# A change to a kernel

A Trainium2 kernel in Tile for eight cores. Each change is traced through the code before it is run; then its result is given, and at the end why.

## The inputs

From the reference program:

~~~python
kernel_name = 'mk_recurrent_d1_jaxref_r8_381217'
~~~

The reference program's inputs, by name, type and shape, before any split over the cores:

~~~text
L0_attn_x: bfloat16 [8, 256, 128]
L0_attn_wq: bfloat16 [1024, 128]
L0_attn_w_kv_down: bfloat16 [64, 128]
L0_attn_w_k_up: bfloat16 [1024, 64]
L0_attn_w_v_up: bfloat16 [1024, 64]
L0_attn_wo: bfloat16 [128, 1024]
L0_ffn_gate_w: bfloat16 [128, 8]
L0_ffn_gate_b: bfloat16 [8]
L0_ffn_w1: bfloat16 [8, 128, 512]
L0_ffn_b1: bfloat16 [8, 512]
L0_ffn_w2: bfloat16 [8, 512, 128]
L0_ffn_b2: bfloat16 [8, 128]
~~~

## The kernel

This version passes the check below.

~~~python
import numpy as np
import ml_dtypes
from concourse import mybir, bass
F = mybir.dt.float32
B = mybir.dt.bfloat16
U32 = mybir.dt.uint32
I32 = mybir.dt.int32
A = mybir.ActivationFunctionType
O = mybir.AluOpType
E = 7
QADD = (1, 1)
ORDER = """
fill:t fill:t fill:t fill:t fill:t fill:t fill:t fill:t fill:t fill:t fill:t fill:t fill:t fill:t fill:t fill:t bn1:v
TxT:t bn0:v sgw:t fill:t fill:t ag1:v exT:s fill:t sg:v misc2:g ag0:v fill:t fill:t nmean:v vpe:v lgt:t misc:g fill:t
fill:t lga0:v Twk:t lga1:v pow:g Twd:t fill:t ewk1:v ewk0:s fill:t fill:t lgb1:v ewd:s Twq1:t lgb0:v xn0:v Twq0:t
mx0:v mx1:v xn1:v Txn0:t fill:t ix1:v ewq1:s fill:t ix0:v Txn1:t exn0:v esb:v fill:t lat0:t es:v ewq0:s exn1:v bes:t
onef0:v onef1:v two0:t ees:v lat1:t elat0:s lat2:t qp00:t elat1:s nm0:v elat2:s kp0:t nm1:v nm3:v qe00:s oneh:v kp1:t
xm0:g nm6:v nm4:v qp01:t ke01:s xm6:v two1:t nm5:v qp11:t nm2:v ke10:s xm4:v qp10:t sqk01:g xm2:v ewo1:s L100:t
sqk10:v qe10:s L110:t qe11:v L130:t sqq00:s sqq10:g L161:t ke11:v L1b:t ewo0:s L121:t qs1:v ke00:s L131:t kc1:g L151:t
qe01:s qc1:v L101:t L140:t sqk00:s ks1:v L120:t L150:t sqq01:s wvo0:t qa1:v sqq11:s nrk0:t qs0:v L141:t ks0:g ewvo0:s
wvo1:t nrq1:t sqk11:v ewvo1:s L111:t ka1:v L160:t gelu1:s nrq0:t qc0:v nrk1:t gelu0:s sc112:t chk:v sc113:t sc111:t
kc0:v qa0:g table:s sc110:t m2100:t m2000:t ka0:v chm:t m2101:t m2110:t chi:s m2111:t zero:s m2112:t m2113:t ex111:s
m2001:t ym11:v m2002:t ex112:s dm11:g m2003:t m2102:t ex113:s ym00:v sc000:t dm12:g sc002:t ex110:s sc001:t sc003:t
dm13:v m2103:t ex003:s dm10:g m300:t ym10:v ex000:s m2010:t m2011:t dm03:v m2012:t ex001:s m2013:t dm00:g sc101:t
ex002:s ym01:v sc103:t sc100:t dm01:g sc102:t av00:t ex100:s av03:t dm02:g rec00:v m301:t nrm00:v ex102:s av01:t
av10:t rec03:v rec01:v ex101:s nrm03:v av02:t tra00:t nrm01:v th0:s tra03:t ex103:s rec10:v gg0:v av11:t rec02:v
eat00:s nrm10:v tra01:t eat03:s av12:t rec11:v nrm02:v eat01:s av13:t nrm11:s rec12:v tra02:t nrm12:v woo01:t woo00:t
rec13:v eat02:v woo03:t nrm13:s tra12:t tra11:t eat12:v woo02:t tra10:t eat11:v m310:t fina0:v eat10:v tra13:t finb0:v
m311:t eat13:v woo11:t th1:s woo12:t woo13:t gg1:v woo10:t fina1:v finb1:v
"""
BANK = dict(kv.split("=") for kv in """
warm=7 at00=7 at01=4 at02=4 at03=1 at10=3 at11=4 at12=2 at13=4 av00=5 av01=6 av02=5 av03=1 av10=0 av11=3 av12=2 av13=1
es=3 g=1 good=7 h0=1 h1=7 k00=3 k01=5 k10=1 k11=0 lat=0 lat2=1 norm=3 o0=5 o1=3 q00=2 q01=6 q10=5 q11=2 s000=0 s001=5
s002=6 s003=7 s100=0 s101=3 s102=7 s103=2 s110=4 s111=6 s112=0 s113=2 wd=1 wk=0 wo=4 wq=2 wvo0=6 wvo1=4 xT=0 xn=1 y0=4
y00=1 y01=1 y1=0 y10=3 y11=5
""".split())
def input_shard_spec():
    return {"L0_attn_x": (("core_a", "core_b", "hbm"), None, None)}
def _tables():
    order = np.array([2 * y + c for c in range(2) for y in range(16)])
    inv = 1.0 / 10000.0 ** (np.arange(0, 64, 2, dtype=np.float32) / 64.0)
    fr = (np.arange(256, dtype=np.float32)[:, None] * inv[None, :].astype(np.float32)).T[order]
    cos = np.tile(np.cos(fr), (4, 1))
    sin = np.tile(np.sin(fr), (4, 1))
    return np.concatenate([cos, sin, -sin], axis=1).astype(np.float32)
def kernel(tc, ins, outs):
    nc = tc.nc
    bf = ml_dtypes.bfloat16
    out = outs[0]
    x = ins["L0_attn_x"][0]
    wq, wkd, wku, wvu, wo = (ins["L0_attn_" + n] for n in ("wq", "w_kv_down", "w_k_up", "w_v_up", "wo"))
    gw, gb, w1, b1, w2, b2 = (ins["L0_ffn_" + n] for n in ("gate_w", "gate_b", "w1", "b1", "w2", "b2"))
    trig_d = nc.inline_tensor(_tables().astype(bf), name="trig")
    small = np.zeros((128, 16), np.float32)
    small[:, 0:8] = np.arange(8)[None, :]
    small[0:8, 8] = small[32:40, 8] = np.arange(8)
    small_d = nc.inline_tensor(small, name="small")
    with tc.sbuf_pool(name="sb", bufs=1) as sb, tc.psum_pool(name="pm", bufs=1) as pm, tc.manual_schedule():
        def T(shape, dt, name):
            return sb.tile(shape, dt, name=name)
        R = {}
        def op(name):
            def reg(fn):
                R[name] = fn
                return fn
            return reg
        psum = {}
        def P(name, dt=F):
            if name not in psum:
                psum[name] = pm.tile([128, 512 if dt == F else 1024], dt, name="p_" + name, tag="b" + BANK[name])
            return psum[name]
        def evac(e, dst, src):
            if e == "s":
                nc.scalar.activation(dst, src, A.Copy)
            else:
                nc.vector.tensor_copy(dst, src)
        ones = T([128, 256], B, "ones")
        nc.vector.memset(ones[:], 1.0)
        warm = T([128, 1], F, "warm")
        nc.scalar.activation(warm[:], ones[:, 0:1], A.Gelu)
        ident = T([128, 128], B, "ident")
        nc.gpsimd.affine_select(ident[:], ones[:, 0:128], pattern=[[1, 128]], base=0, channel_multiplier=-1,
                                compare_op=O.is_equal, fill=0.0)
        mhalf = T([128, 2], F, "mhalf")
        nc.gpsimd.memset(mhalf[:], -0.5)
        wvbd = T([128, 8, 128], B, "wvbd")
        nc.vector.memset(wvbd[:], 0.0)
        tri = T([128, 128], B, "tri")
        xt = T([128, 2, 128], B, "xt")
        nc.sync.dma_start(out=xt[:], in_=x.rearrange("(t p) d -> p t d", p=128))
        wku_n = T([128, 4, 2, 64], B, "wku_n")
        nc.scalar.dma_start(out=wku_n[:], in_=wku.rearrange("(i p c) l -> p i c l", i=4, c=2))
        gw_s = T([128, 8], B, "gw_s")
        nc.sync.dma_start(out=gw_s[:], in_=gw[:, :])
        wq_n = T([128, 8, 128], B, "wq_n")
        nc.scalar.dma_start(out=wq_n[:].rearrange("p (i c) d -> p i c d", c=2), in_=wq.rearrange("(i p c) d -> p i c d", i=4, c=2))
        wkd_n = T([64, 128], B, "wkd_n")
        nc.sync.dma_start(out=wkd_n[:], in_=wkd[:, :])
        gb_s = T([128, 8], B, "gb_s")
        nc.gpsimd.dma_start(out=gb_s[:], in_=gb.rearrange("(o e) -> o e", o=1).broadcast_to([128, 8]))
        small_s = T([128, 16], F, "small_s")
        nc.gpsimd.dma_start(out=small_s[:], in_=small_d[:, :])
        trig = T([128, 3, 256], B, "trig")
        nc.sync.dma_start(out=trig[:], in_=trig_d[:, :].rearrange("p (a t) -> p a t", a=3))
        wo_n = T([128, 8, 128], B, "wo_n")
        nc.sync.dma_start(out=wo_n[:], in_=wo.rearrange("o (c d) -> o c d", d=128))
        w1_s = [T([128, n, 512], B, f"w1_{o}") for o, n in ((0, 2), (2, 3), (5, 2))]
        for w, (o, n) in zip(w1_s, ((0, 2), (2, 3), (5, 2))):
            nc.sync.dma_start(out=w[:], in_=w1[1 + o:1 + o + n].rearrange("e d h -> d e h"))
        b1_s = T([40, 512], B, "b1_s")
        for r in (0, 32):
            nc.gpsimd.dma_start(out=b1_s[r:r + 8, :], in_=b1[:, :])
        wv4 = wvu.rearrange("(c two d) l -> two d c l", two=2, d=64)
        nc.sync.dma_start(out=wvbd[0:64, :, 0:64], in_=wv4[0])
        nc.sync.dma_start(out=wvbd[64:128, :, 64:128], in_=wv4[1])
        b2_s = T([8, 128], B, "b2_s")
        nc.sync.dma_start(out=b2_s[:], in_=b2[:, :])
        w2_s = [T([128, n, 4, 128], B, f"w2_{o}") for o, n in ((0, 4), (4, 3))]
        for w, (o, n) in zip(w2_s, ((0, 4), (4, 3))):
            nc.sync.dma_start(out=w[:], in_=w2[1 + o:1 + o + n].rearrange("e (p c) d -> p e c d", c=4))
        iota8 = small_s[:, 0:8]
        iotap = small_s[0:40, 8:9]
        lat1 = T([128, 2, 65], B, "lat1")
        pw = P("warm")
        @op("fill")
        def _(e):
            nc.tensor.matmul(pw[:, 0:128], lhsT=ones[:, 0:128], rhs=ones[:, 0:128], start=True, stop=True)
        st = T([128, 2, 6], F, "st")
        mv = T([128, 2, 2], F, "mv")
        rstd = T([128, 2], F, "rstd")
        vpe = T([128, 2], F, "vpe")
        nmean = T([128, 2], F, "nmean")
        xT = T([128, 2, 128], B, "xT")
        xn = T([128, 2, 128], B, "xn")
        xnT = T([128, 2, 128], B, "xnT")
        xnT2 = xnT[:].rearrange("p a b -> p (a b)")
        sg = T([128, 8], F, "sg")
        lg0 = T([128, 2, 8], F, "lg0")
        lg = T([128, 2, 8], F, "lg")
        latT = T([128, 2, 128], B, "latT")
        for t in range(2):
            op(f"bn{t}")(lambda e, t=t: nc.vector.bn_stats(st[:, t, :], xt[:, t, :]))
            op(f"ag{t}")(lambda e, t=t: nc.vector.bn_aggr(mv[:, t, :], st[:, t, :]))
            op(f"xn{t}")(lambda e, t=t: nc.vector.tensor_scalar(xn[:, t, :], xt[:, t, :], mv[:, t, 0:1], rstd[:, t:t + 1], op0=O.subtract, op1=O.mult))
            op(f"Txn{t}")(lambda e, t=t: nc.tensor.transpose(P("xn", B)[:, t * 128:(t + 1) * 128], xn[:, t, :], ident[:]))
            op(f"exn{t}")(lambda e, t=t: evac(e, xnT[:, t, :], P("xn", B)[:, t * 128:(t + 1) * 128]))
            op(f"lat{t}")(lambda e, t=t: nc.tensor.matmul(P("lat")[:, t * 128:(t + 1) * 128], lhsT=wdT[:], rhs=xnT[:, t, :], start=True, stop=True))
            op(f"elat{t}")(lambda e, t=t: evac(e, latT[:, t, :], P("lat")[:, t * 128:(t + 1) * 128]))
            op(f"lga{t}")(lambda e, t=t: nc.vector.scalar_tensor_tensor(lg0[:, t, :], sg[:], nmean[:, t:t + 1], P("g")[:, t * 8:t * 8 + 8], op0=O.mult, op1=O.add))
            op(f"lgb{t}")(lambda e, t=t: nc.vector.scalar_tensor_tensor(lg[:, t, :], lg0[:, t, :], rstd[:, t:t + 1], gb_s[:], op0=O.mult, op1=O.add))
        op("vpe")(lambda e: nc.vector.tensor_scalar(vpe[:], mv[:, :, 1], 1e-5, None, op0=O.add))
        op("pow")(lambda e: nc.gpsimd.tensor_tensor(rstd[:], vpe[:], mhalf[:], op=O.pow))
        op("nmean")(lambda e: nc.vector.tensor_scalar(nmean[:], mv[:, :, 0], -1.0, None, op0=O.mult))
        @op("misc")
        def _(e):
            nc.gpsimd.memset(lat1[:], 1.0)
            nc.gpsimd.affine_select(tri[:], ones[:, 0:128], pattern=[[1, 128]], base=0, channel_multiplier=-1,
                                    compare_op=O.is_ge, fill=0.0)
        @op("TxT")
        def _(e):
            for t in range(2):
                nc.tensor.transpose(P("xT", B)[:, t * 128:(t + 1) * 128], xt[:, t, :], ident[:])
        op("exT")(lambda e: evac(e, xT[:].rearrange("p a b -> p (a b)"), P("xT", B)[:, 0:256]))
        op("sgw")(lambda e: nc.tensor.matmul(P("g")[:, 16:24], lhsT=ones[:, 0:128], rhs=gw_s[:], start=True, stop=True))
        @op("lgt")
        def _(e):
            for t in range(2):
                nc.tensor.matmul(P("g")[:, t * 8:t * 8 + 8], lhsT=xT[:, t, :], rhs=gw_s[:], start=True, stop=True)
        op("sg")(lambda e: nc.vector.tensor_copy(sg[:], P("g")[:, 16:24]))
        wkT = [T([128, 2, 4, 2, 16], B, f"wkT{a}") for a in range(2)]
        wqT = [T([128, 4, 4, 2, 16], B, f"wqT{a}") for a in range(2)]
        wdT = T([128, 128], B, "wdT")
        op("Twd")(lambda e: nc.tensor.transpose(P("wd", B)[:, 0:64], wkd_n[:], ident[0:64, 0:64]))
        op("ewd")(lambda e: evac(e, wdT[:].rearrange("p (n l) -> p n l", n=2), P("wd", B)[:, 0:64].unsqueeze(1).to_broadcast([128, 2, 64])))
        @op("Twk")
        def _(e):
            for i in range(4):
                for c in range(2):
                    for h in range(2):
                        r = slice(64 * h, 64 * h + 64)
                        nc.tensor.transpose(P("wk", B)[r, (2 * i + c) * 64:(2 * i + c + 1) * 64], wku_n[r, i, c], ident[r, r])
        for a in range(2):
            @op(f"ewk{a}")
            def _(e, a=a):
                for c in range(2):
                    evac(e, wkT[a][:, :, :, c], P("wk", B)[:, 0:512].rearrange("d (i c h a y) -> d c a h i y", i=4, c=2, h=2, a=2)[:, c, a])
        for n, w, dst, rows in (("wq", wq_n, wqT, 128),):
            def Tw(e, n, w, rows, hh):
                for c in range(4 * hh, 4 * hh + 4):
                    nc.tensor.transpose(P(n, B)[0:rows, c * 128:(c + 1) * 128], w[:, c, :], ident[:])
            def ew(e, n, dst, rows, a):
                v = P(n, B)[0:rows, :].rearrange("d (i c g a y) -> d g a i c y", i=4, c=2, g=4, a=2)
                for c in range(2):
                    evac(e, dst[a][:, :, :, c], v[:, :, a, :, c])
            for hh in range(2):
                op(f"T{n}{hh}")(lambda e, n=n, w=w, rows=rows, hh=hh: Tw(e, n, w, rows, hh))
            for a in range(2):
                op(f"e{n}{a}")(lambda e, n=n, dst=dst, rows=rows, a=a: ew(e, n, dst, rows, a))
        @op("lat2")
        def _(e):
            for t in range(2):
                nc.tensor.matmul(P("lat2")[:, t * 64:(t + 1) * 64], lhsT=xnT[:, t, :], rhs=wdT[:, 0:64], start=True, stop=True)
        op("elat2")(lambda e: evac(e, lat1[:, :, 0:64], P("lat2")[:, 0:128].rearrange("p (t l) -> p t l", t=2)))
        mx = T([128, 2, 8], F, "mx")
        ix = T([128, 2, 8], U32, "ix")
        es = T([128, 2], F, "es")
        esb = T([128, 2], B, "esb")
        onef = T([128, 2, 8], F, "onef")
        esbc = T([128, 256], B, "esbc")
        xmT = T([128, E, 256], B, "xmT")
        nmask = T([128, E, 256], B, "nmask")
        onehT = T([40, 2, 128], B, "onehT")
        onehT2 = onehT[:].rearrange("p a b -> p (a b)")
        for t in range(2):
            op(f"mx{t}")(lambda e, t=t: nc.vector.max(mx[:, t, :], lg[:, t, :]))
            op(f"ix{t}")(lambda e, t=t: nc.vector.max_index(ix[:, t, :], mx[:, t, :], lg[:, t, :]))
            op(f"onef{t}")(lambda e, t=t: nc.vector.tensor_scalar(onef[:, t, :], iota8, es[:, t:t + 1], None, op0=O.is_equal))
        op("esb")(lambda e: nc.vector.tensor_tensor(esb[:], ix[:, :, 0], ix[:, :, 1], op=O.max))
        op("es")(lambda e: nc.vector.tensor_copy(es[:], esb[:]))
        @op("bes")
        def _(e):
            for t in range(2):
                nc.tensor.matmul(P("es")[:, t * 128:(t + 1) * 128], lhsT=esb[:, t:t + 1].to_broadcast([128, 128]), rhs=ident[:], start=True, stop=True)
        op("ees")(lambda e: evac(e, esbc[:], P("es")[:, 0:256]))
        op("oneh")(lambda e: nc.vector.tensor_scalar(onehT2, esbc[0:40, :], iotap, None, op0=O.is_equal))
        eng = {"v": nc.vector, "g": nc.gpsimd}
        for x_ in range(E):
            op(f"nm{x_}")(lambda e, x_=x_: nc.vector.tensor_scalar(nmask[:, x_], esbc[:], float(x_ + 1), None, op0=O.is_equal))
        for o_, n_ in ((0, 2), (2, 2), (4, 2), (6, 1)):
            op(f"xm{o_}")(lambda e, o_=o_, n_=n_: eng[e].tensor_tensor(
                xmT[:, o_:o_ + n_, :], nmask[:, o_:o_ + n_, :], xnT2.unsqueeze(1).to_broadcast([128, n_, 256]), op=O.mult))
        qr, kr, qc, qs, kc, ks, kk, qq = ([T([128, 4, 2, 128], B, f"{n}{t}") for t in range(2)]
                                      for n in ("qr", "kr", "qc", "qs", "kc", "ks", "kk", "qq"))
        for n, w, src, r, c, s in (("q", wqT, xnT, qr, qc, qs), ("k", wkT, latT, kr, kc, ks)):
            for t in range(2):
                for gg in range(2):
                    def kproj(e, t=t):
                        for g2 in range(2):
                            for a in range(2):
                                for h in range(2):
                                    nc.tensor.matmul(P(f"k{t}{h}")[:, (g2 * 2 + a) * 128:(g2 * 2 + a + 1) * 128],
                                                     lhsT=wkT[a][64 * h:64 * h + 64, g2].rearrange("d i c y -> d (i c y)"),
                                                     rhs=latT[64 * h:64 * h + 64, t, :], start=True, stop=True, tile_position=(64 * h, 0))
                    def proj(e, n=n, w=w, src=src, t=t, gg=gg):
                        p = P(f"{n}{t}{gg}")
                        for g2 in range(2):
                            for a in range(2):
                                nc.tensor.matmul(p[:, (g2 * 2 + a) * 128:(g2 * 2 + a + 1) * 128],
                                                 lhsT=w[a][:, gg * 2 + g2].rearrange("d i c y -> d (i c y)"), rhs=src[:, t, :], start=True, stop=True)
                    def pev(e, n=n, r=r, t=t, gg=gg):
                        evac(e, r[t][:, 2 * gg:2 * gg + 2].rearrange("p g a t -> p (g a t)"), P(f"{n}{t}{gg}")[:])
                    if n == "q":
                        op(f"qp{t}{gg}")(proj)
                    elif gg == 0:
                        op(f"kp{t}")(kproj)
                    op(f"{n}e{t}{gg}")(pev)
                def rc(e, r=r, c=c, t=t):
                    cosb = trig[:, 0, t * 128:(t + 1) * 128]
                    eng[e].tensor_tensor(c[t][:].rearrange("p g a t -> p (g a) t"), r[t][:].rearrange("p g a t -> p (g a) t"),
                                         cosb.unsqueeze(1).to_broadcast([128, 8, 128]), op=O.mult)
                def rs(e, r=r, s=s, t=t):
                    sinb = trig[:, 1:3, t * 128:(t + 1) * 128]
                    eng[e].tensor_tensor(s[t][:, :, ::-1], r[t][:], sinb.unsqueeze(1).to_broadcast([128, 4, 2, 128]), op=O.mult)
                def ad(e, s=s, c=c, o=kk if n == "k" else qq, t=t):
                    eng[e].tensor_tensor(*(v[t][:].rearrange("p g a t -> p (g a t)") for v in (o, c, s)), op=O.add)
                op(f"{n}c{t}")(rc)
                op(f"{n}s{t}")(rs)
                op(f"{n}a{t}")(ad)
        w1v = [w[:].rearrange("d e (p c) -> d e c p", c=4) for w in w1_s]
        w1e = [w1v[0][:, 0], w1v[0][:, 1], w1v[1][:, 0], w1v[1][:, 1], w1v[1][:, 2], w1v[2][:, 0], w1v[2][:, 1]]
        b1v = b1_s[:].rearrange("e (p c) -> e c p", c=4)
        hT = T([128, 4, 256], B, "hT")
        done1 = [0, 0]
        for hh in range(2):
            def l1b(e):
                for j in range(2):
                    for h in range(2):
                        r = slice(32 * h, 32 * h + 8)
                        nc.tensor.matmul(P(f"h{h}")[:, j * 256:(j + 1) * 256], lhsT=b1v[r, 2 * h + j, :], rhs=onehT2[r],
                                         start=(done1[h] == 0 and j == 0), stop=(done1[h] == E and j == 1), tile_position=(32 * h, 0))
                for h in range(2):
                    done1[h] += 1
            op("L1b")(l1b)
            def l1(e, x_, hh):
                for j, c in enumerate((2 * hh, 2 * hh + 1)):
                    nc.tensor.matmul(P(f"h{hh}")[:, j * 256:(j + 1) * 256], lhsT=w1e[x_][:, c, :],
                                     rhs=xmT[:, x_],
                                     start=(done1[hh] == 0 and j == 0), stop=(done1[hh] == E and j == 1))
                done1[hh] += 1
            for x_ in range(E):
                op(f"L1{x_}{hh}")(lambda e, x_=x_, hh=hh: l1(e, x_, hh))
            op(f"gelu{hh}")(lambda e, hh=hh: nc.scalar.activation(hT[:, 2 * hh:2 * hh + 2, :].rearrange("p c t -> p (c t)"), P(f"h{hh}")[:], A.Gelu))
        op("table")(lambda e: nc.scalar.activation(warm[:], ones[:, 0:1], A.Exp))
        sq = {(n, t): T([128, 4, 2, 128], B, f"sq{n}{t}") for n in "qk" for t in range(2)}
        okn = T([128, 1], F, "okn")
        okj = T([128, 64], B, "okj")
        goodi = T([1, 1], I32, "goodi")
        onesf = T([128, 128], F, "onesf")
        ind4 = T([128, 4], B, "ind4")
        @op("misc2")
        def _(e):
            nc.gpsimd.memset(onesf[:], 1.0)
            nc.gpsimd.affine_select(ind4[:], ones[:, 0:4], pattern=[[-32, 4]], base=0, channel_multiplier=1, compare_op=O.is_ge, fill=0.0)
            nc.gpsimd.affine_select(ind4[:], ind4[:], pattern=[[32, 4]], base=31, channel_multiplier=-1, compare_op=O.is_ge, fill=0.0)
        for k_, (n, t) in enumerate(sq):
            src = (qr if n == "q" else kr)[t]
            for gg in range(2):
                def square(e, o=sq[n, t], src=src, gg=gg):
                    o, i = (v[:, 2 * gg:2 * gg + 2].rearrange("p g a t -> p (g a t)") for v in (o, src))
                    if e == "s":
                        nc.scalar.activation(o, i, A.Square)
                    else:
                        eng[e].tensor_tensor(o, i, i, op=O.mult)
                def norms(e, o=sq[n, t], k_=k_):
                    for g in range(4):
                        for a in range(2):
                            nc.tensor.matmul(P("norm")[:, 16 * k_ + 4 * g:16 * k_ + 4 * g + 4], lhsT=o[:, g, a, :], rhs=ind4[:],
                                             start=(a == 0), stop=(a == 1))
                op(f"sq{n}{t}{gg}")(square)
            op(f"nr{n}{t}")(norms)
        op("chk")(lambda e: nc.vector.scalar_tensor_tensor(okj[:], P("norm")[:, 0:64], 576.0, ones[:, 0:64], op0=O.is_le, op1=O.mult, accum_out=okn[:]))
        op("chm")(lambda e: nc.tensor.matmul(P("good")[0:1, 0:1], lhsT=okn[:], rhs=onesf[:, 0:1], start=True, stop=True))
        op("chi")(lambda e: evac(e, goodi[:], P("good")[0:1, 0:1]))
        @op("zero")
        def _(e):
            v = nc.values_load(goodi[0:1, 0:1], engines=[mybir.EngineType.Activation], min_val=0, max_val=128 * 64)
            begun = [p[:] for k, p in psum.items() if k[0] == "s"]
            with tc.If(v < 128 * 64):
                for k in [k.rearrange("p g a t -> p (g a t)") for k in (kk[0][:], kk[1][:])] + begun:
                    nc.scalar.activation(k, k, A.Copy, scale=0.0)
        PT = {}
        for qb, kb in ((0, 0), (1, 0), (1, 1)):
            for g in range(4):
                def sc(e, qb=qb, kb=kb, g=g):
                    n = 0
                    last = 1 if QADD[qb] else 3
                    for a in range(2):
                        for rhs in (qq[qb][:, g, a],) if QADD[qb] else (qc[qb][:, g, a], qs[qb][:, g, a]):
                            for i in range(4):
                                nc.tensor.matmul(P(f"s{qb}{kb}{i}")[:, g * 128:(g + 1) * 128], lhsT=kk[kb][32 * i:32 * i + 32, g, a, :],
                                                 rhs=rhs[32 * i:32 * i + 32], start=(n == 0), stop=(n == last),
                                                 tile_position=(32 * i, 0))
                            n += 1
                op(f"sc{qb}{kb}{g}")(sc)
            for i in range(4):
                PT[qb, kb, i] = T([128, 4, 128], B, f"e{qb}{kb}{i}")
                op(f"ex{qb}{kb}{i}")(lambda e, qb=qb, kb=kb, i=i: nc.scalar.activation(
                    PT[qb, kb, i][:].rearrange("p g q -> p (g q)"), P(f"s{qb}{kb}{i}")[:], A.Exp, scale=0.125))
                def dm(e, t):
                    if e == "v":
                        nc.vector.tensor_tensor(t[:], t[:], tri[:].unsqueeze(1).to_broadcast([128, 4, 128]), op=O.mult)
                    else:
                        nc.gpsimd.affine_select(t[:], t[:], pattern=[[0, 4], [1, 128]], base=0, channel_multiplier=-1,
                                                compare_op=O.is_ge, fill=0.0)
                if qb == kb:
                    op(f"dm{qb}{i}")(lambda e, t=PT[qb, kb, i]: dm(e, t))
        An = [T([128, 16, 64], B, f"An{t}") for t in range(2)]
        AT = [T([128, 8, 128], B, f"AT{t}") for t in range(2)]
        rl = [T([128, 16], F, f"rl{t}") for t in range(2)]
        woT = T([128, 8, 128], B, "woT")
        wvo = T([128, 8, 128], B, "wvo")
        gg_ = [T([128, 128], F, f"g{t}") for t in range(2)]
        tmp = [T([128, 128], F, f"tmp{t}") for t in range(2)]
        mine = [T([128, 128], B, f"mine{t}") for t in range(2)]
        every = [T([n, 8, 256], B, f"every{k}") for k, n in enumerate((64, 32, 32))]
        for hh in range(2):
            def two(e, hh):
                for c in range(4 * hh, 4 * hh + 4):
                    nc.tensor.transpose(P("wo", B)[:, c * 128:(c + 1) * 128], wo_n[:, c, :], ident[:])
            def twvo(e, hh):
                for c in range(4):
                    nc.tensor.matmul(P(f"wvo{hh}")[:, c * 128:(c + 1) * 128], lhsT=wvbd[:, 4 * hh + c, :], rhs=woT[:, 4 * hh + c, :], start=True, stop=True)
            op(f"two{hh}")(lambda e, hh=hh: two(e, hh))
            op(f"ewo{hh}")(lambda e, hh=hh: evac(e, woT[:, 4 * hh:4 * hh + 4].rearrange("p c o -> p (c o)"), P("wo", B)[:, 512 * hh:512 * hh + 512]))
            op(f"wvo{hh}")(lambda e, hh=hh: twvo(e, hh))
            op(f"ewvo{hh}")(lambda e, hh=hh: evac(e, wvo[:, 4 * hh:4 * hh + 4].rearrange("p c o -> p (c o)"), P(f"wvo{hh}")[:]))
        done_s = {}
        def av(qb, i, sfx=""):
            p = P(f"av{qb}{i}{sfx}")[:, 0:260].rearrange("p (g l) -> p g l", g=4)
            for g in range(4):
                for kb in range(qb + 1):
                    nc.tensor.matmul(p[:, g, :], lhsT=PT[qb, kb, i][:, g, :], rhs=lat1[:, kb, :], start=(kb == 0), stop=(kb == qb))
        def rec(qb, i, sfx=""):
            p = P(f"av{qb}{i}{sfx}")[:, 0:260].rearrange("p (g l) -> p g l", g=4)
            nc.vector.reciprocal(rl[qb][:, 4 * i:4 * i + 4], p[:, :, 64])
        def nrm(qb, i, e, sfx=""):
            p = P(f"av{qb}{i}{sfx}")[:, 0:260].rearrange("p (g l) -> p g l", g=4)
            if e == "v":
                nc.vector.tensor_tensor(An[qb][:, 4 * i:4 * i + 4, :], p[:, :, 0:64],
                                        rl[qb][:, 4 * i:4 * i + 4].unsqueeze(2).to_broadcast([128, 4, 64]), op=O.mult)
            else:
                for g in range(4):
                    nc.scalar.activation(An[qb][:, 4 * i + g, :], p[:, g, 0:64], A.Copy, scale=rl[qb][:, 4 * i + g:4 * i + g + 1])
        def tra(qb, i, sfx=""):
            for c in (2 * i, 2 * i + 1):
                nc.tensor.transpose(P(f"at{qb}{i}{sfx}", B)[:, (c % 2) * 128:(c % 2 + 1) * 128], An[qb][:, 2 * c:2 * c + 2, :].rearrange("p h l -> p (h l)"), ident[:])
        def eat(qb, i, e, sfx=""):
            evac(e, AT[qb][:, 2 * i:2 * i + 2].rearrange("p c t -> p (c t)"), P(f"at{qb}{i}{sfx}", B)[:, 0:256])
        def woo(qb, i, sfx=""):
            k = f"o{qb}{sfx}"
            n = done_s.get(k, 0)
            for j, c in enumerate((2 * i, 2 * i + 1)):
                nc.tensor.matmul(P(k)[:, 0:128], lhsT=AT[qb][:, c, :], rhs=wvo[:, c, :], start=(n == 0 and j == 0), stop=(n == 3 and j == 1))
            done_s[k] = n + 1
        def fina(t, sfx=""):
            nc.vector.tensor_tensor(tmp[t][:], P(f"o{t}{sfx}")[:, 0:128], gg_[t][:], op=O.mult)
        for qb in range(2):
            for i in range(4):
                op(f"av{qb}{i}")(lambda e, qb=qb, i=i: av(qb, i))
                op(f"rec{qb}{i}")(lambda e, qb=qb, i=i: rec(qb, i))
                op(f"nrm{qb}{i}")(lambda e, qb=qb, i=i: nrm(qb, i, e))
                op(f"tra{qb}{i}")(lambda e, qb=qb, i=i: tra(qb, i))
                op(f"eat{qb}{i}")(lambda e, qb=qb, i=i: eat(qb, i, e))
                op(f"woo{qb}{i}")(lambda e, qb=qb, i=i: woo(qb, i))
            op(f"fina{qb}")(lambda e, qb=qb: fina(qb))
            op(f"finb{qb}")(lambda e, qb=qb: eng[e].tensor_tensor(mine[qb][:], tmp[qb][:], xt[:, qb, :], op=O.add))
        ym = [T([128, E, 128], B, f"ym{t}") for t in range(2)]
        th = [T([128, 128], F, f"th{t}") for t in range(2)]
        for t in range(2):
            for hh, (o, n) in enumerate(((0, 4), (4, 3))):
                def m2(e, t=t, hh=hh, c=0, n=n):
                    nc.tensor.matmul(P(f"y{t}{hh}")[:, 0:n * 128].rearrange("p (e o) -> p e o", e=n), lhsT=hT[:, c, t * 128:(t + 1) * 128],
                                     rhs=w2_s[hh][:, :, c, :], start=(c == 0), stop=(c == 3))
                for c in range(4):
                    op(f"m2{t}{hh}{c}")(lambda e, f=m2, c=c: f(e, c=c))
                op(f"ym{t}{hh}")(lambda e, t=t, hh=hh, o=o, n=n: nc.vector.tensor_tensor(
                    ym[t][:, o:o + n, :], P(f"y{t}{hh}")[:, 0:n * 128].rearrange("p (e o) -> p e o", e=n),
                    onef[:, t, 1 + o:1 + o + n].unsqueeze(2).to_broadcast([128, n, 128]), op=O.mult))
            def m3(e, t, hh):
                if hh == 0:
                    nc.tensor.matmul(P(f"y{t}")[:, 0:128], lhsT=onehT[0:8, t, :], rhs=b2_s[:], start=True, stop=False)
                for x_ in (range(4), range(4, E))[hh]:
                    nc.tensor.matmul(P(f"y{t}")[:, 0:128], lhsT=ident[:], rhs=ym[t][:, x_, :], start=False, stop=(x_ == E - 1))
            for hh in range(2):
                op(f"m3{t}{hh}")(lambda e, t=t, hh=hh: m3(e, t, hh))
            op(f"th{t}")(lambda e, t=t: nc.scalar.activation(th[t][:], P(f"y{t}")[:, 0:128], A.Tanh))
            op(f"gg{t}")(lambda e, t=t: nc.vector.scalar_tensor_tensor(gg_[t][:], th[t][:], 1.0, P(f"y{t}")[:, 0:128], op0=O.add, op1=O.mult))
        def with_max(t):
            n = 128 * (t + 1)
            for h in range(16):
                i, g = h // 4, h % 4
                r = slice(32 * i, 32 * i + 32)
                ps = pm.tile([128, 512], F, name=f"fs{t}{h}", tag=f"b{h % 2}")
                for kb in range(t + 1):
                    terms = [(q[t][r, g, a, :], kk[kb][r, g, a, :])
                             for a in range(2) for q in ((qq,) if QADD[t] else (qc, qs))]
                    for j, (q, k) in enumerate(terms):
                        nc.tensor.matmul(ps[:, kb * 128:kb * 128 + 128], lhsT=q, rhs=k, start=(j == 0), stop=(j == len(terms) - 1),
                                         tile_position=(32 * i, 0))
                sc = T([128, 256], F, f"fsc{t}{h % 2}") if h < 2 else sc2[h % 2]
                m = T([128, 2], F, f"fm{t}{h % 2}") if h < 2 else m2_[h % 2]
                pe = T([128, 256], B, f"fp{t}{h % 2}") if h < 2 else pe2[h % 2]
                if h == 0:
                    sc2, m2_, pe2 = [sc], [m], [pe]
                elif h == 1:
                    sc2.append(sc), m2_.append(m), pe2.append(pe)
                nc.vector.tensor_copy(sc[:, 0:n], ps[:, 0:n])
                nc.gpsimd.affine_select(sc[:, n - 128:n], sc[:, n - 128:n], pattern=[[-1, 128]], base=0, channel_multiplier=1,
                                        compare_op=O.is_ge, fill=-3e38)
                nc.vector.tensor_reduce(m[:, 0:1], sc[:, 0:n], axis=mybir.AxisListType.X, op=O.max)
                nc.vector.tensor_scalar(m[:, 1:2], m[:, 0:1], -0.125, None, op0=O.mult)
                nc.scalar.activation(pe[:, 0:n], sc[:, 0:n], A.Exp, bias=m[:, 1:2], scale=0.125)
                pt = pm.tile([128, 1024], B, name=f"ft{t}{h}", tag=f"b{2 + h % 2}")
                for kb in range(t + 1):
                    nc.tensor.transpose(pt[:, kb * 128:kb * 128 + 128], pe[:, kb * 128:kb * 128 + 128], ident[:])
                for kb in range(t + 1):
                    nc.vector.tensor_copy(PT[t, kb, i][:, g, :], pt[:, kb * 128:kb * 128 + 128])
            for i in range(4):
                BANK[f"av{t}{i}f"], BANK[f"at{t}{i}f"], BANK[f"o{t}f"] = "4", "5", "6"
                av(t, i, "f"), rec(t, i, "f"), nrm(t, i, "v", "f"), tra(t, i, "f"), eat(t, i, "v", "f"), woo(t, i, "f")
            fina(t, "f")
            nc.gpsimd.tensor_tensor(mine[t][:], tmp[t][:], xt[:, t, :], op=O.add)
        def guard():
            v = nc.values_load(goodi[0:1, 0:1], engines=[mybir.EngineType.PE, mybir.EngineType.Activation, mybir.EngineType.DVE,
                                                         mybir.EngineType.Pool], min_val=0, max_val=128 * 64)
            with tc.If(v < 128 * 64):
                for t in range(2):
                    R[f"ka{t}"]("v")
                with_max(0)
                with_max(1)
        for o in ORDER.split():
            name, e = o.split(":")
            R[name](e)
        with tc.collective(replica_groups=[list(range(8))], shared_outs=[e[:] for e in every], sems=3) as cc:
            pieces = ((0, 0, 64), (1, 0, 32), (1, 32, 64))
            guard()
            for n, (t, a, b) in enumerate(pieces):
                cc.remote_dma_broadcast_einops(every[n][:], mine[t][2 * a:2 * b, :], remote_sem=cc.sems[n],
                                               repeat="R (q two) f -> S q R (two f)", sizes={"two": 2})
            for n, (t, a, b) in enumerate(pieces):
                cc.wait_inc(cc.sems[n], 16, acquire=[every[n][:]])
                (nc.scalar if n == 1 else nc.sync).dma_start(
                    out=out[:, t * 128 + 2 * a:t * 128 + 2 * b, :].rearrange("b (q two) d -> q b (two d)", two=2), in_=every[n][:])
~~~

## The check

Each version is built for the chip and then run in the instruction-level simulator with its race detector on. The run must end, and the outputs must be finite and agree with the reference within bounds. A version can fail by a data race, a semaphore race, a deadlock, NaN or inf, wrong values, a read of memory that it has not written, or a refusal by the build. The simulator fills memory that was never written with NaN and refuses most reads of bytes that still belong to an earlier tile. Tile gives a tile its slot at its first write; tiles of one tag take their slots in the order in which the code first writes them, while other ready work may be reordered; a deadlock over slots is found when the kernel is built.

## Change 1, to the kernel above

~~~diff
--- before.py
+++ after.py
@@ -11,22 +11,21 @@
 QADD = (1, 1)
 ORDER = """
 fill:t fill:t fill:t fill:t fill:t fill:t fill:t fill:t fill:t fill:t fill:t fill:t fill:t fill:t fill:t fill:t bn1:v
-TxT:t bn0:v sgw:t fill:t fill:t ag1:v exT:s fill:t sg:v misc2:g ag0:v fill:t fill:t nmean:v vpe:v lgt:t misc:g fill:t
-fill:t lga0:v Twk:t lga1:v pow:g Twd:t fill:t ewk1:v ewk0:s fill:t fill:t lgb1:v ewd:s Twq1:t lgb0:v xn0:v Twq0:t
-mx0:v mx1:v xn1:v Txn0:t fill:t ix1:v ewq1:s fill:t ix0:v Txn1:t exn0:v esb:v fill:t lat0:t es:v ewq0:s exn1:v bes:t
-onef0:v onef1:v two0:t ees:v lat1:t elat0:s lat2:t qp00:t elat1:s nm0:v elat2:s kp0:t nm1:v nm3:v qe00:s oneh:v kp1:t
-xm0:g nm6:v nm4:v qp01:t ke01:s xm6:v two1:t nm5:v qp11:t nm2:v ke10:s xm4:v qp10:t sqk01:g xm2:v ewo1:s L100:t
-sqk10:v qe10:s L110:t qe11:v L130:t sqq00:s sqq10:g L161:t ke11:v L1b:t ewo0:s L121:t qs1:v ke00:s L131:t kc1:g L151:t
-qe01:s qc1:v L101:t L140:t sqk00:s ks1:v L120:t L150:t sqq01:s wvo0:t qa1:v sqq11:s nrk0:t qs0:v L141:t ks0:g ewvo0:s
-wvo1:t nrq1:t sqk11:v ewvo1:s L111:t ka1:v L160:t gelu1:s nrq0:t qc0:v nrk1:t gelu0:s sc112:t chk:v sc113:t sc111:t
-kc0:v qa0:g table:s sc110:t m2100:t m2000:t ka0:v chm:t m2101:t m2110:t chi:s m2111:t zero:s m2112:t m2113:t ex111:s
-m2001:t ym11:v m2002:t ex112:s dm11:g m2003:t m2102:t ex113:s ym00:v sc000:t dm12:g sc002:t ex110:s sc001:t sc003:t
-dm13:v m2103:t ex003:s dm10:g m300:t ym10:v ex000:s m2010:t m2011:t dm03:v m2012:t ex001:s m2013:t dm00:g sc101:t
-ex002:s ym01:v sc103:t sc100:t dm01:g sc102:t av00:t ex100:s av03:t dm02:g rec00:v m301:t nrm00:v ex102:s av01:t
-av10:t rec03:v rec01:v ex101:s nrm03:v av02:t tra00:t nrm01:v th0:s tra03:t ex103:s rec10:v gg0:v av11:t rec02:v
-eat00:s nrm10:v tra01:t eat03:s av12:t rec11:v nrm02:v eat01:s av13:t nrm11:s rec12:v tra02:t nrm12:v woo01:t woo00:t
-rec13:v eat02:v woo03:t nrm13:s tra12:t tra11:t eat12:v woo02:t tra10:t eat11:v m310:t fina0:v eat10:v tra13:t finb0:v
-m311:t eat13:v woo11:t th1:s woo12:t woo13:t gg1:v woo10:t fina1:v finb1:v
+bn0:v sgw:t fill:t fill:t ag1:v fill:t sg:v misc2:g ag0:v fill:t fill:t nmean:v vpe:v lgt:t misc:g fill:t fill:t
+lga0:v lga1:v pow:g fill:t fill:t fill:t lgb1:v lgb0:v xn0:v mx0:v mx1:v xn1:v Txn0:t fill:t ix1:v fill:t ix0:v Txn1:t
+exn0:v esb:v fill:t lat0:t es:v exn1:v bes:t onef0:v onef1:v ees:v lat1:t elat0:s lat2:t qp00:t elat1:s nm0:v elat2:s
+kp0:t nm1:v nm3:v qe00:s oneh:v kp1:t xm0:g nm6:v nm4:v qp01:t ke01:s xm6:v nm5:v qp11:t nm2:v ke10:s xm4:v qp10:t
+sqk01:g xm2:v L100:t sqk10:v qe10:s L110:t qe11:v L130:t sqq00:s sqq10:g L161:t ke11:v L1b:t L121:t qs1:v ke00:s
+L131:t kc1:g L151:t qe01:s qc1:v L101:t L140:t sqk00:s ks1:v L120:t L150:t sqq01:s wvo0:t qa1:v sqq11:s nrk0:t qs0:v
+L141:t ks0:g ewvo0:s wvo1:t nrq1:t sqk11:v ewvo1:s L111:t ka1:v L160:t gelu1:s nrq0:t qc0:v nrk1:t gelu0:s sc112:t
+chk:v sc113:t sc111:t kc0:v qa0:g table:s sc110:t m2100:t m2000:t ka0:v chm:t m2101:t m2110:t chi:s m2111:t zero:s
+m2112:t m2113:t ex111:s m2001:t ym11:v m2002:t ex112:s dm11:g m2003:t m2102:t ex113:s ym00:v sc000:t dm12:g sc002:t
+ex110:s sc001:t sc003:t dm13:v m2103:t ex003:s dm10:g m300:t ym10:v ex000:s m2010:t m2011:t dm03:v m2012:t ex001:s
+m2013:t dm00:g sc101:t ex002:s ym01:v sc103:t sc100:t dm01:g sc102:t av00:t ex100:s av03:t dm02:g rec00:v m301:t
+nrm00:v ex102:s av01:t av10:t rec03:v rec01:v ex101:s nrm03:v av02:t tra00:t nrm01:v th0:s tra03:t ex103:s rec10:v
+gg0:v av11:t rec02:v eat00:s nrm10:v tra01:t eat03:s av12:t rec11:v nrm02:v eat01:s av13:t nrm11:s rec12:v tra02:t
+nrm12:v woo01:t woo00:t rec13:v eat02:v woo03:t nrm13:s tra12:t tra11:t eat12:v woo02:t tra10:t eat11:v m310:t fina0:v
+eat10:v tra13:t finb0:v m311:t eat13:v woo11:t th1:s woo12:t woo13:t gg1:v woo10:t fina1:v finb1:v
 """
 BANK = dict(kv.split("=") for kv in """
 warm=7 at00=7 at01=4 at02=4 at03=1 at10=3 at11=4 at12=2 at13=4 av00=5 av01=6 av02=5 av03=1 av10=0 av11=3 av12=2 av13=1
@@ -37,9 +36,8 @@
 def input_shard_spec():
     return {"L0_attn_x": (("core_a", "core_b", "hbm"), None, None)}
 def _tables():
-    order = np.array([2 * y + c for c in range(2) for y in range(16)])
     inv = 1.0 / 10000.0 ** (np.arange(0, 64, 2, dtype=np.float32) / 64.0)
-    fr = (np.arange(256, dtype=np.float32)[:, None] * inv[None, :].astype(np.float32)).T[order]
+    fr = (np.arange(256, dtype=np.float32)[:, None] * inv[None, :].astype(np.float32)).T
     cos = np.tile(np.cos(fr), (4, 1))
     sin = np.tile(np.sin(fr), (4, 1))
     return np.concatenate([cos, sin, -sin], axis=1).astype(np.float32)
@@ -89,21 +87,26 @@
         xt = T([128, 2, 128], B, "xt")
         nc.sync.dma_start(out=xt[:], in_=x.rearrange("(t p) d -> p t d", p=128))
         wku_n = T([128, 4, 2, 64], B, "wku_n")
-        nc.scalar.dma_start(out=wku_n[:], in_=wku.rearrange("(i p c) l -> p i c l", i=4, c=2))
+        nc.scalar.dma_start(out=wku_n[:], in_=wku.rearrange("(i h r) l -> r i h l", i=4, h=2))
         gw_s = T([128, 8], B, "gw_s")
-        nc.sync.dma_start(out=gw_s[:], in_=gw[:, :])
-        wq_n = T([128, 8, 128], B, "wq_n")
-        nc.scalar.dma_start(out=wq_n[:].rearrange("p (i c) d -> p i c d", c=2), in_=wq.rearrange("(i p c) d -> p i c d", i=4, c=2))
-        wkd_n = T([64, 128], B, "wkd_n")
-        nc.sync.dma_start(out=wkd_n[:], in_=wkd[:, :])
+        nc.scalar.dma_start(out=gw_s[:], in_=gw[:, :])
+        xT = T([128, 1, 256], B, "xT")
+        nc.sync.dma_start_transpose(out=xT[:], in_=x)
+        wdT = T([128, 2, 64], B, "wdT")
+        for r in range(2):
+            nc.sync.dma_start_transpose(out=wdT[:, r:r + 1, :], in_=wkd[:, :])
+        wqT = T([128, 1, 1024], B, "wqT")
+        nc.sync.dma_start_transpose(out=wqT[:], in_=wq[:, :])
+        wkT = T([128, 4, 128], B, "wkT")
+        nc.sync.dma_start_transpose(out=wkT[:], in_=wku_n[:].rearrange("r i h l -> r (i h l)"))
+        woT = T([128, 8, 128], B, "woT")
+        nc.sync.dma_start_transpose(out=woT[:], in_=wo[:, :])
         gb_s = T([128, 8], B, "gb_s")
         nc.gpsimd.dma_start(out=gb_s[:], in_=gb.rearrange("(o e) -> o e", o=1).broadcast_to([128, 8]))
         small_s = T([128, 16], F, "small_s")
         nc.gpsimd.dma_start(out=small_s[:], in_=small_d[:, :])
         trig = T([128, 3, 256], B, "trig")
-        nc.sync.dma_start(out=trig[:], in_=trig_d[:, :].rearrange("p (a t) -> p a t", a=3))
-        wo_n = T([128, 8, 128], B, "wo_n")
-        nc.sync.dma_start(out=wo_n[:], in_=wo.rearrange("o (c d) -> o c d", d=128))
+        nc.scalar.dma_start(out=trig[:], in_=trig_d[:, :].rearrange("p (a t) -> p a t", a=3))
         w1_s = [T([128, n, 512], B, f"w1_{o}") for o, n in ((0, 2), (2, 3), (5, 2))]
         for w, (o, n) in zip(w1_s, ((0, 2), (2, 3), (5, 2))):
             nc.sync.dma_start(out=w[:], in_=w1[1 + o:1 + o + n].rearrange("e d h -> d e h"))
@@ -130,7 +133,6 @@
         rstd = T([128, 2], F, "rstd")
         vpe = T([128, 2], F, "vpe")
         nmean = T([128, 2], F, "nmean")
-        xT = T([128, 2, 128], B, "xT")
         xn = T([128, 2, 128], B, "xn")
         xnT = T([128, 2, 128], B, "xnT")
         xnT2 = xnT[:].rearrange("p a b -> p (a b)")
@@ -144,7 +146,7 @@
             op(f"xn{t}")(lambda e, t=t: nc.vector.tensor_scalar(xn[:, t, :], xt[:, t, :], mv[:, t, 0:1], rstd[:, t:t + 1], op0=O.subtract, op1=O.mult))
             op(f"Txn{t}")(lambda e, t=t: nc.tensor.transpose(P("xn", B)[:, t * 128:(t + 1) * 128], xn[:, t, :], ident[:]))
             op(f"exn{t}")(lambda e, t=t: evac(e, xnT[:, t, :], P("xn", B)[:, t * 128:(t + 1) * 128]))
-            op(f"lat{t}")(lambda e, t=t: nc.tensor.matmul(P("lat")[:, t * 128:(t + 1) * 128], lhsT=wdT[:], rhs=xnT[:, t, :], start=True, stop=True))
+            op(f"lat{t}")(lambda e, t=t: nc.tensor.matmul(P("lat")[:, t * 128:(t + 1) * 128], lhsT=wdT[:].rearrange("d n l -> d (n l)"), rhs=xnT[:, t, :], start=True, stop=True))
             op(f"elat{t}")(lambda e, t=t: evac(e, latT[:, t, :], P("lat")[:, t * 128:(t + 1) * 128]))
             op(f"lga{t}")(lambda e, t=t: nc.vector.scalar_tensor_tensor(lg0[:, t, :], sg[:], nmean[:, t:t + 1], P("g")[:, t * 8:t * 8 + 8], op0=O.mult, op1=O.add))
             op(f"lgb{t}")(lambda e, t=t: nc.vector.scalar_tensor_tensor(lg[:, t, :], lg0[:, t, :], rstd[:, t:t + 1], gb_s[:], op0=O.mult, op1=O.add))
@@ -156,50 +158,16 @@
             nc.gpsimd.memset(lat1[:], 1.0)
             nc.gpsimd.affine_select(tri[:], ones[:, 0:128], pattern=[[1, 128]], base=0, channel_multiplier=-1,
                                     compare_op=O.is_ge, fill=0.0)
-        @op("TxT")
-        def _(e):
-            for t in range(2):
-                nc.tensor.transpose(P("xT", B)[:, t * 128:(t + 1) * 128], xt[:, t, :], ident[:])
-        op("exT")(lambda e: evac(e, xT[:].rearrange("p a b -> p (a b)"), P("xT", B)[:, 0:256]))
         op("sgw")(lambda e: nc.tensor.matmul(P("g")[:, 16:24], lhsT=ones[:, 0:128], rhs=gw_s[:], start=True, stop=True))
         @op("lgt")
         def _(e):
             for t in range(2):
-                nc.tensor.matmul(P("g")[:, t * 8:t * 8 + 8], lhsT=xT[:, t, :], rhs=gw_s[:], start=True, stop=True)
+                nc.tensor.matmul(P("g")[:, t * 8:t * 8 + 8], lhsT=xT[:, 0, t * 128:(t + 1) * 128], rhs=gw_s[:], start=True, stop=True)
         op("sg")(lambda e: nc.vector.tensor_copy(sg[:], P("g")[:, 16:24]))
-        wkT = [T([128, 2, 4, 2, 16], B, f"wkT{a}") for a in range(2)]
-        wqT = [T([128, 4, 4, 2, 16], B, f"wqT{a}") for a in range(2)]
-        wdT = T([128, 128], B, "wdT")
-        op("Twd")(lambda e: nc.tensor.transpose(P("wd", B)[:, 0:64], wkd_n[:], ident[0:64, 0:64]))
-        op("ewd")(lambda e: evac(e, wdT[:].rearrange("p (n l) -> p n l", n=2), P("wd", B)[:, 0:64].unsqueeze(1).to_broadcast([128, 2, 64])))
-        @op("Twk")
-        def _(e):
-            for i in range(4):
-                for c in range(2):
-                    for h in range(2):
-                        r = slice(64 * h, 64 * h + 64)
-                        nc.tensor.transpose(P("wk", B)[r, (2 * i + c) * 64:(2 * i + c + 1) * 64], wku_n[r, i, c], ident[r, r])
-        for a in range(2):
-            @op(f"ewk{a}")
-            def _(e, a=a):
-                for c in range(2):
-                    evac(e, wkT[a][:, :, :, c], P("wk", B)[:, 0:512].rearrange("d (i c h a y) -> d c a h i y", i=4, c=2, h=2, a=2)[:, c, a])
-        for n, w, dst, rows in (("wq", wq_n, wqT, 128),):
-            def Tw(e, n, w, rows, hh):
-                for c in range(4 * hh, 4 * hh + 4):
-                    nc.tensor.transpose(P(n, B)[0:rows, c * 128:(c + 1) * 128], w[:, c, :], ident[:])
-            def ew(e, n, dst, rows, a):
-                v = P(n, B)[0:rows, :].rearrange("d (i c g a y) -> d g a i c y", i=4, c=2, g=4, a=2)
-                for c in range(2):
-                    evac(e, dst[a][:, :, :, c], v[:, :, a, :, c])
-            for hh in range(2):
-                op(f"T{n}{hh}")(lambda e, n=n, w=w, rows=rows, hh=hh: Tw(e, n, w, rows, hh))
-            for a in range(2):
-                op(f"e{n}{a}")(lambda e, n=n, dst=dst, rows=rows, a=a: ew(e, n, dst, rows, a))
         @op("lat2")
         def _(e):
             for t in range(2):
-                nc.tensor.matmul(P("lat2")[:, t * 64:(t + 1) * 64], lhsT=xnT[:, t, :], rhs=wdT[:, 0:64], start=True, stop=True)
+                nc.tensor.matmul(P("lat2")[:, t * 64:(t + 1) * 64], lhsT=xnT[:, t, :], rhs=wdT[:, 0, :], start=True, stop=True)
         op("elat2")(lambda e: evac(e, lat1[:, :, 0:64], P("lat2")[:, 0:128].rearrange("p (t l) -> p t l", t=2)))
         mx = T([128, 2, 8], F, "mx")
         ix = T([128, 2, 8], U32, "ix")
@@ -239,14 +207,14 @@
                             for a in range(2):
                                 for h in range(2):
                                     nc.tensor.matmul(P(f"k{t}{h}")[:, (g2 * 2 + a) * 128:(g2 * 2 + a + 1) * 128],
-                                                     lhsT=wkT[a][64 * h:64 * h + 64, g2].rearrange("d i c y -> d (i c y)"),
+                                                     lhsT=wkT[64 * h:64 * h + 64, :, g2 * 64 + a * 32:g2 * 64 + a * 32 + 32],
                                                      rhs=latT[64 * h:64 * h + 64, t, :], start=True, stop=True, tile_position=(64 * h, 0))
                     def proj(e, n=n, w=w, src=src, t=t, gg=gg):
                         p = P(f"{n}{t}{gg}")
                         for g2 in range(2):
                             for a in range(2):
                                 nc.tensor.matmul(p[:, (g2 * 2 + a) * 128:(g2 * 2 + a + 1) * 128],
-                                                 lhsT=w[a][:, gg * 2 + g2].rearrange("d i c y -> d (i c y)"), rhs=src[:, t, :], start=True, stop=True)
+                                                 lhsT=w[:, 0, :].rearrange("d (i f) -> d i f", i=4)[:, :, (gg * 2 + g2) * 64 + a * 32:(gg * 2 + g2) * 64 + a * 32 + 32], rhs=src[:, t, :], start=True, stop=True)
                     def pev(e, n=n, r=r, t=t, gg=gg):
                         evac(e, r[t][:, 2 * gg:2 * gg + 2].rearrange("p g a t -> p (g a t)"), P(f"{n}{t}{gg}")[:])
                     if n == "q":
@@ -357,21 +325,15 @@
         An = [T([128, 16, 64], B, f"An{t}") for t in range(2)]
         AT = [T([128, 8, 128], B, f"AT{t}") for t in range(2)]
         rl = [T([128, 16], F, f"rl{t}") for t in range(2)]
-        woT = T([128, 8, 128], B, "woT")
         wvo = T([128, 8, 128], B, "wvo")
         gg_ = [T([128, 128], F, f"g{t}") for t in range(2)]
         tmp = [T([128, 128], F, f"tmp{t}") for t in range(2)]
         mine = [T([128, 128], B, f"mine{t}") for t in range(2)]
         every = [T([n, 8, 256], B, f"every{k}") for k, n in enumerate((64, 32, 32))]
         for hh in range(2):
-            def two(e, hh):
-                for c in range(4 * hh, 4 * hh + 4):
-                    nc.tensor.transpose(P("wo", B)[:, c * 128:(c + 1) * 128], wo_n[:, c, :], ident[:])
             def twvo(e, hh):
                 for c in range(4):
                     nc.tensor.matmul(P(f"wvo{hh}")[:, c * 128:(c + 1) * 128], lhsT=wvbd[:, 4 * hh + c, :], rhs=woT[:, 4 * hh + c, :], start=True, stop=True)
-            op(f"two{hh}")(lambda e, hh=hh: two(e, hh))
-            op(f"ewo{hh}")(lambda e, hh=hh: evac(e, woT[:, 4 * hh:4 * hh + 4].rearrange("p c o -> p (c o)"), P("wo", B)[:, 512 * hh:512 * hh + 512]))
             op(f"wvo{hh}")(lambda e, hh=hh: twvo(e, hh))
             op(f"ewvo{hh}")(lambda e, hh=hh: evac(e, wvo[:, 4 * hh:4 * hh + 4].rearrange("p c o -> p (c o)"), P(f"wvo{hh}")[:]))
         done_s = {}
~~~

### Trace

1. The hunks in order.
- `ORDER` loses TxT, exT, Twk, Twd, ewk0/1, ewd, Twq0/1, ewq0/1, two0/1 and ewo0/1. The first line, with sixteen fills and `bn1:v`, stays.
- `_tables` drops the row permutation `order`.
- Load block: `wku_n` gets a new source view. `gw_s` and `trig` move to the scalar queue. `wq_n`, `wkd_n` and `wo_n` go. `xT` [128,1,256], `wdT` [128,2,64], `wqT` [128,1,1024], `wkT` [128,4,128] and `woT` [128,8,128] are written by six `nc.sync.dma_start_transpose` calls.
- The old `xT` tile goes; `lat` flattens `wdT`; `lgt` and `lat2` index the new shapes.
- The PE transposes and their evacuations go, and with them PSUM names xT, wk, wd, wq, wo (banks 0, 0, 1, 2, 4).
- `kproj` and `proj` take new lhsT slices.
- The old `woT` tile and the `two`/`ewo` ops go.

2. Names in `ORDER`. Do all remaining names exist, and was any needed op dropped? Readers of the removed results are lgt (xT), lat and lat2 (wdT), kp (wkT), qp (wqT) and wvo (woT). Each now reads a DMA-written tile of that name. The tiles are allocated and written before any op is traced, so the first writer precedes each first read, and Tile adds the DMA wait. Surviving chains keep their order: `Txn0 … Txn1 exn0 … lat0 … exn1 bes … lat1 elat0 lat2 qp00 elat1`. lat1's matmul follows exn1. No reader is left without a writer.

3. `xT`. The source x is [256,128] and the output is [128,1,256], so xT[d,0,t] = x[t,d]. `lgt` uses `xT[:, 0, t * 128:(t + 1) * 128]`: columns 0–127 for t=0 and 128–255 for t=1. Contraction is over d=128 with `gw_s` [128,8]; out is [128,8]. This equals the old two-block transpose.

4. `wdT`. wkd is [64,128]; each transpose writes [128,1,64], r=0 at elements 0–63 and r=1 at 64–127, byte offset 128, a multiple of 32. `lat` views it as [128,128], giving latT rows 0–63 and 64–127 both equal to the latent, as the old `to_broadcast([128, 2, 64])` did. `lat2` takes [:,0,:], 64 columns. The two writes are disjoint.

5. `wku_n` and `wkT`. The load is "(i h r) l -> r i h l" with i=4, h=2, hence r=128, from 1024 rows; shape [128,4,2,64] matches. The transpose source is [128,512]; the output is [128,4,128] with wkT[64h+l, i, r] = wku[256i+128h+r, l], the usual blocks of 128 source columns.
In kproj, h=0, g2=0, a=0 takes r 0–31 for i=0..3: rows 256i+0..31, head 4i, first half. Middle: h=1, g2=0, a=1 takes r 32–63: rows 256i+160..191, head 4i+2, second half. Last: h=1, g2=1, a=1 takes r 96–127: rows 256i+224..255. The head is 4i+2h+g2, stored by `pev` at group 2gg+g2 with bank name `k{t}{h}`; gg equals h. This agrees with the old mapping.

6. `wqT`. wqT[d,0,row] = wq[row,d]. The view "d (i f)" has f=256, and the slice begins at (gg*2+g2)*64+a*32. First trip: rows 256i+0..31. Middle gg=1,g2=0,a=0: f=128..159. Last: f=224..255. The stationary operand is [128,4,32], 128 columns at step 256 between runs. Partition comes from dim 0 alone and later dims are element steps, which is the operand form the Trainium skill gives in "SBUF — State Buffer". 4×32=128 fits the array. Nothing printed shows a builder limit to two dims; `m2` already passes a three-dim moving operand. For K the operand starts at partition 0 or 64 with matching `tile_position`.

7. Rotary order. Before, output row 32i+16c+y held feature 2y+c, and the tables followed with `order`. Now row 32i+f holds feature f. Are tables and both projections in the same order? fr is [32,256] with row f the frequency f, tiled four times. Q and K both use natural order, so the dot product and rotation match. `rs` swaps the a dimension with sin and -sin unchanged. `ind4` sums whole groups of 32 rows, insensitive to the permutation. The fallback uses the same kk and qq. No stale permutation remains.

8. `woT`. wo is [128 o, 1024]; output [128,8,128] gives woT[d,c,o] = wo[o,128c+d]. The removed `two` gave column block c as wo_n[:,c,:] transposed, the same values. `twvo` indexes 4*hh+c up to 7.

9. Transpose rules. The Trainium skill ("DMA: Bandwidth & Descriptors") wants HWDGE, an SBUF destination, a 2-byte dtype, a partition dimension that is a multiple of 16, 32-byte alignment, and no concurrent transposing streams. All six are on nc.sync; sources are bf16 (x was loaded into a bf16 tile by sync, which cannot cast); source rows 256, 64, 1024, 128, 128; destinations are in SBUF. One stream only, so the two-stream corruption does not apply. The SBUF source `wku_n` is written by the scalar-queue DMA; the transpose on SP reads a tile, so Tile inserts the wait. Same-queue DMAs are unordered in completion, but no transpose reads another's output.

10. Transposes against remote writes. A peer's broadcast could in principle arrive while this core transposes; the skill reports a hang when such writes close a cycle. Each core sends `mine` only after its own attention, which consumed wqT, wkT and woT; Tile also serializes transposes with remote sends on a core. A cycle of cores would need each to send while transposing; Tile's serialization on each core rules that out.

11. PSUM tags. Only tiles leave: bank 0 loses xT and wk, bank 1 wd, bank 2 wq, bank 4 wo. First writes of the survivors keep their relative order and readers, so no new slot wait appears. Start flags are unchanged. `begun` selects names with k[0]=="s", unaffected. SBUF falls: wq_n, wo_n and wkd_n disappear while the transposed tiles keep their sizes.

12. Queue moves. `gw_s` on ACT is read by sgw through Tile's dependency; `trig` likewise by qc/kc. SP waits on `wku_n` inside its stream, and that producer is on ACT with no dependence back on SP, so no cycle.

13. Weighing. The riskiest new accesses are the SBUF-source transpose with a blocked [128,4,128] output and the three-dim lhsT slices. Index maps close the first (wkT[64h+l,i,r]), and the 128-column count closes the second. The residual doubt is a builder rule not shown. The forecast is a pass.

Verdict before the run: it passes the check (chance of passing: 77 in 100).

### Result

The version was refused by the build.

~~~text
AssertionError: matmul: the stationary operand (lhsT) lowers to [[1024, 128], [256, 4], [1, 32]], which must be a [K, M] pattern with exactly one free dimension (got 3 dims including the partition dim); slice or rearrange lhsT so its free dims merge (the compiler back end: "RHS AP can only have one free dimension")
~~~

## Trying a fix

The refused operand is `proj`'s lhsT: partition step 1024 is the row of `wqT`, and [256, 4], [1, 32] are four runs of 32 columns. They cannot merge because 256 is not 32. A stationary operand may have one free dimension, so step 6 was wrong. The change brought this in by keeping weight rows in natural order in `wqT` and slicing them in the matmul. `kproj` has the same slip: 128 times 4, then 1 times 32. The repair can make the 128 columns (i, f) contiguous for every (g, a). No single step selects them from the natural order, so this repair sets the order before the transpose. Loading i and f onto partitions 32i+f, with (g, a) as blocks of 128 columns, does this and keeps the DMA transposes.

~~~diff
--- before.py
+++ after.py
@@ -88,5 +88,8 @@
         nc.sync.dma_start(out=xt[:], in_=x.rearrange("(t p) d -> p t d", p=128))
         wku_n = T([128, 4, 2, 64], B, "wku_n")
-        nc.scalar.dma_start(out=wku_n[:], in_=wku.rearrange("(i h r) l -> r i h l", i=4, h=2))
+        for i in range(4):
+            for h in range(2):
+                nc.scalar.dma_start(out=wku_n[32 * i:32 * i + 32, :, h, :],
+                                    in_=wku[256 * i + 128 * h:256 * i + 128 * h + 128, :].rearrange("(k f) l -> f k l", k=4))
         gw_s = T([128, 8], B, "gw_s")
         nc.scalar.dma_start(out=gw_s[:], in_=gw[:, :])
@@ -96,6 +99,10 @@
         for r in range(2):
             nc.sync.dma_start_transpose(out=wdT[:, r:r + 1, :], in_=wkd[:, :])
-        wqT = T([128, 1, 1024], B, "wqT")
-        nc.sync.dma_start_transpose(out=wqT[:], in_=wq[:, :])
+        wq_n = T([128, 8, 128], B, "wq_n")
+        for i in range(4):
+            nc.scalar.dma_start(out=wq_n[32 * i:32 * i + 32, :, :],
+                                in_=wq[256 * i:256 * i + 256, :].rearrange("(k f) d -> f k d", k=8))
+        wqT = T([128, 8, 128], B, "wqT")
+        nc.sync.dma_start_transpose(out=wqT[:], in_=wq_n[:].rearrange("p k d -> p (k d)"))
         wkT = T([128, 4, 128], B, "wkT")
         nc.sync.dma_start_transpose(out=wkT[:], in_=wku_n[:].rearrange("r i h l -> r (i h l)"))
@@ -208,5 +215,5 @@
                                 for h in range(2):
                                     nc.tensor.matmul(P(f"k{t}{h}")[:, (g2 * 2 + a) * 128:(g2 * 2 + a + 1) * 128],
-                                                     lhsT=wkT[64 * h:64 * h + 64, :, g2 * 64 + a * 32:g2 * 64 + a * 32 + 32],
+                                                     lhsT=wkT[64 * h:64 * h + 64, g2 * 2 + a, :],
                                                      rhs=latT[64 * h:64 * h + 64, t, :], start=True, stop=True, tile_position=(64 * h, 0))
                     def proj(e, n=n, w=w, src=src, t=t, gg=gg):
@@ -215,5 +222,5 @@
                             for a in range(2):
                                 nc.tensor.matmul(p[:, (g2 * 2 + a) * 128:(g2 * 2 + a + 1) * 128],
-                                                 lhsT=w[:, 0, :].rearrange("d (i f) -> d i f", i=4)[:, :, (gg * 2 + g2) * 64 + a * 32:(gg * 2 + g2) * 64 + a * 32 + 32], rhs=src[:, t, :], start=True, stop=True)
+                                                 lhsT=w[:, (gg * 2 + g2) * 2 + a, :], rhs=src[:, t, :], start=True, stop=True)
                     def pev(e, n=n, r=r, t=t, gg=gg):
                         evac(e, r[t][:, 2 * gg:2 * gg + 2].rearrange("p g a t -> p (g a t)"), P(f"{n}{t}{gg}")[:])
~~~

Both stationary operands become 128 contiguous columns after the partition dimension, and row 32i+f still holds feature f of the same head, so the tables stay right. The wq source is now a [128, 1024] SBUF view, a form whose K counterpart was traced without refusal. Added are twelve plain loads of at most three dimensions and 2 KiB per partition for `wq_n`. The transposes wait on several loads. Remaining doubt is in the simulated transposes and their ordering against the collective. Chance of passing: 77 in 100.

The patched version passed the check.

The run confirms that lhsT slices of 128 adjacent columns pass the build and the check; the patched version was not run on a chip. The patch cures the fault for the check. It gives up the transpose of `wq` straight from DRAM, which now passes through `wq_n`. Eight of the twelve loads replace the one load of `wku_n`. The `kproj` edit was never tested alone.

## Why change 1 failed

The rule comes from the message: a matmul's stationary operand must be a [K, M] pattern with exactly one free dimension. `qp00` stands before `kp0` in `ORDER`, so `proj` met the assertion first.

Before the change, `ewq0`/`ewq1` and `ewk0`/`ewk1` packed these columns, so the free dimensions of `"d i c y -> d (i c y)"` merged into one.

On a chip. The build refuses this version, so no program exists and nothing reaches a chip.

The trace in hindsight. Step 6 went wrong. It worked out "The stationary operand is [128,4,32]", the shape that was refused, and then closed on "Nothing printed shows a builder limit to two dims; `m2` already passes a three-dim moving operand". That precedent is for `rhs`, not `lhsT`. The operand form it took from the Trainium skill is a general one; the message is narrower and decides.

The printed code held a hint: the passing kernel flattened both weight operands with `"d (i c y)"`, and the change itself flattened `wdT` with `"d (n l)"` for `lhsT`. The new slices were the only stationary operands left with two free dimensions that do not merge.

Step 5 mapped the heads of `kproj` correctly but never lowered its operand to steps and counts. Step 13 said "the 128-column count closes the second"; a count of columns does not show that they merge into one dimension. The patched version keeps the head mapping of step 5 and the feature order of step 7; it changes where the columns lie and how `wku_n` and `wq_n` are loaded.

To carry over. When a change removes a packing copy and slices a matmul's `lhsT` straight from a wider tile, write out its [step, count] pairs and check that the free ones merge into one. A moving operand with more dimensions is no precedent.
